# A change to a kernel

A Trainium2 kernel in raw Bass. Each change is traced through the code before it is run; then its result is given, and at the end why.

## The inputs

From the reference program:

~~~python
kernel_name = 'mk_conv_seq_d4_conv_nchw1024_f5b9f1'
~~~

The reference program's inputs, by name, type and shape:

~~~text
x: float32 [2, 1024, 64, 64]
L0_conv_w1: float32 [256, 1024, 1, 1]
L0_conv_g1: float32 [256]
L0_conv_b1: float32 [256]
L0_conv_m1: float32 [256]
L0_conv_v1: float32 [256]
L0_conv_w_off: float32 [18, 256, 3, 3]
L0_conv_b_off: float32 [18]
L0_conv_w2: float32 [256, 256, 3, 3]
L0_conv_g2: float32 [256]
L0_conv_b2: float32 [256]
L0_conv_m2: float32 [256]
L0_conv_v2: float32 [256]
L0_conv_w3: float32 [1024, 256, 1, 1]
L0_conv_g3: float32 [1024]
L0_conv_b3: float32 [1024]
L0_conv_m3: float32 [1024]
L0_conv_v3: float32 [1024]
L1_conv_w1: float32 [256, 1024, 1, 1]
L1_conv_w2: float32 [256, 256, 3, 3]
L1_conv_w3: float32 [1024, 256, 1, 1]
L1_conv_scale1: float32 [256]
L1_conv_bias1: float32 [256]
L1_conv_scale2: float32 [256]
L1_conv_bias2: float32 [256]
L1_conv_scale3: float32 [1024]
L1_conv_bias3: float32 [1024]
L2_conv_w1: float32 [256, 1024, 1, 1]
L2_conv_gn1_scale: float32 [256]
L2_conv_gn1_bias: float32 [256]
L2_conv_w_off: float32 [27, 256, 3, 3]
L2_conv_b_off: float32 [27]
L2_conv_w2: float32 [256, 256, 3, 3]
L2_conv_gn2_scale: float32 [256]
L2_conv_gn2_bias: float32 [256]
L2_conv_w3: float32 [1024, 256, 1, 1]
L2_conv_gn3_scale: float32 [1024]
L2_conv_gn3_bias: float32 [1024]
L3_conv_w_conv1: float32 [256, 1024]
L3_conv_bn1_s: float32 [256]
L3_conv_bn1_b: float32 [256]
L3_conv_wq: float32 [256, 256]
L3_conv_bnq_s: float32 [256]
L3_conv_bnq_b: float32 [256]
L3_conv_wk: float32 [256, 256]
L3_conv_bnk_s: float32 [256]
L3_conv_bnk_b: float32 [256]
L3_conv_wv: float32 [256, 256]
L3_conv_bnv_s: float32 [256]
L3_conv_bnv_b: float32 [256]
L3_conv_pos_h: float32 [256, 3, 1]
L3_conv_pos_w: float32 [256, 1, 3]
L3_conv_bnatt_s: float32 [256]
L3_conv_bnatt_b: float32 [256]
L3_conv_w_conv3: float32 [1024, 256]
L3_conv_bn3_s: float32 [1024]
L3_conv_bn3_b: float32 [1024]
~~~

## The kernel

This version passes the check below. Parts that the changes do not touch are left out, as marked.

~~~python
from contextlib import ExitStack, contextmanager
import numpy as np
import concourse.bass as bass
from concourse import mybir
ALU = mybir.AluOpType
ACT = mybir.ActivationFunctionType
AX = mybir.AxisListType
F32 = mybir.dt.float32
U32 = mybir.dt.uint32
ds = bass.ds
P = 128
NB = 2
CIN, CB = 1024, 256
KI, KB = CIN // P, CB // P
H = W = 64
FR = H + 2
PIX = H * W
TP = 512
RT = TP // W
NT = PIX // TP
SUB = TP // P
NSUB = NT * SUB
TAPS = 9
# ... lines 24 to 26 left out
HEADS, HD = 32, 8
HG = P // HD
# ... lines 29 to 32 left out
NOFF = {0: 18, 2: 27}
PARAMS = [("L0_g1", KB), ("L0_b1", KB), ("L0_m1", KB), ("L0_v1", KB),
# ... lines 35 to 43 left out
COLUMN, NPAR = {}, 0
for _name, _n in PARAMS:
# ... lines 46 to 61 stand in the diff
        sems = {}
        def sem(name):
            if name not in sems:
                sems[name] = ctx.enter_context(nc.semaphore(name))
            return sems[name]
        def settle(e):
            e.sem_inc(sem(f"settled_{e.engine.name}"), 1)
        @contextmanager
        def pairs(e, n=NT):
            settle(e)
            with e.Fori(0, n // 2) as i:
                yield i * 2
# ... lines 74 to 83 left out
        def tile_of(a, b, t):
            return a[b].rearrange("(k p) n -> p k n", p=P)[:, :, ds(t * TP, TP)]
        hp = sb("hp", [P, KB, FR, FR])
        hq = sb("hq", [P, KB, FR, FR])
# ... lines 88 to 90 left out
        woffs = sb("woffs", [P, TAPS, KB, 27])
        wqkvs = sb("wqkvs", [P, 3, KB, CB])
        X = [sb("X0", [P, KI, TP]), sb("X1", [P, KI, TP])]
        mid = sb("mid", [P, KB, TP])
        arena = sb("arena", [P, 10592])
# ... lines 96 to 108 stand in the diff
        coefw = sb("coefw", [P, 2, 4, UNITS])
        idxw = sb("idxw", [P, 2, UNITS], U32)
        stats = sb("stats", [P, KI, NT, 6])
# ... lines 112 to 118 stand in the diff
        def view(t, at, *shape):
            n = int(np.prod(shape))
            v = t[:, at:at + n]
            if len(shape) == 2:
                return v.rearrange("p (a b) -> p a b", a=shape[0])
            if len(shape) == 3:
                return v.rearrange("p (a b c) -> p a b c", a=shape[0], b=shape[1])
# ... lines 126 to 132 stand in the diff
        ring = view(arena, 0, RING, 4, CB)
        samp = view(arena, RING * 1024, 2, SUB, CB)
        sampT = view(arena, RING * 1024 + 2048, 2, KB, TP)
        qb = view(arena, 0, KB, PIX)
        lg = view(arena, 8192, SUB, KB * TAPS * HG)
        acc_v = view(arena, 8192 + 1152, KB, TP)
# ... lines 139 to 144 stand in the diff
        acc_ps = ps[:, 6:8, :].rearrange("p a (s c) -> p (a s) c", c=CB)
# ... lines 146 to 148 left out
        DER = {1: (0, KB), 2: (4, KB), 3: (8, KI)}
# ... lines 150 to 152 left out
        def inner(frame, c, t):
            return frame[:, c, ds(t * RT + 1, RT), 1:W + 1]
        def shifted(frame, c, t, tap):
            return frame[:, c, ds(t * RT + tap // 3, RT), tap % 3:tap % 3 + W]
        def rows(ap):
            return ap.rearrange("p (r w) -> p r w", w=W)
# ... lines 159 to 163 left out
        def sbias(key, m):
            s, b = SCALE_BIAS[key]
            return col(s, m), col(b, m)
        TAIL3 = {"C0": lambda m: bn0(3, m), "D": lambda m: sbias("L1_3", m),
                 "H": lambda m: sbias("bn3", m)}
# ... lines 169 to 183 stand in the diff
            sp.dma_start(tab.rearrange("(p r n) -> p r n", p=P, r=17),
                         arena[:, 0:n17].rearrange("p (a n) -> p a n", a=1).broadcast_to([P, 17, n17]))\
# ... lines 186 to 217 left out
            with sp.Fori(0, NB) as b:
                sp.dma_start(w1s[:, :, :], w1[0]).then_inc(sem("w_A"), 16)
                load_tiles(x, b, "A_ld", lambda g0, u: sp.wait_ge(sem("A_mm"), g0 * 2 + 2 * u + 6))
                sp.dma_start(woffs[:, :, :, 0:18], woff[0]).then_inc(sem("w_B0"), 16)
                sp.dma_start(w2s[:, :, :, :], w2[0]).then_inc(sem("w_C0"), 16)
                sp.dma_start(w3s[:, :, :], w3[0]).then_inc(sem("w_C0"), 16)
                sp.wait_ge(sem("A_mm"), b * (2 * NT) + 2 * NT + 4)
# ... lines 225 to 231 stand in the diff
                sp.wait_ge(sem("C0_c1"), b * (2 * NT) + 2 * NT)
                sp.dma_start(w2s[:, :, :, :], w2[1]).then_inc(sem("w_D"), 16)
                sp.dma_start(w3s[:, :, :], w3[1]).then_inc(sem("w_D"), 16)
                sp.dma_start(w1s[:, :, :], w1[2]).then_inc(sem("w_D"), 16)
# ... lines 236 to 255 left out
                        sp.wait_ge(sem("G_rs"), g0 * KI + u * KI + KI + 8)
# ... lines 257 to 261 left out
                sp.wait_ge(sem("G_rs"), b * (NT * KI) + (NT - 1) * KI + 8)
# ... lines 263 to 268 left out
        def _(pool):
# ... lines 270 to 278 left out
                    .then_inc(sem("s_inv"), 1)
# ... lines 280 to 291 stand in the diff
                for u in range(2):
                    pool.wait_ge(sem(bname + f"_st{u}"), b * (NT * 32) + NT * 32)
                with pairs(pool) as t0:
                    g0 = b * NT + t0
                    for u in range(2):
# ... lines 297 to 300 left out
                        for n in range(UNITS):
# ... lines 302 to 304 left out
                            nc.gpsimd.indirect_dma_start(
                                out=ring[:, n % RING, :, :].rearrange("p a b -> p (a b)"), out_offset=None,
                                in_=tab_rows,
# ... lines 308 to 313 stand in the diff
                gathers("C0", "B0", b)
                for i in (1, 2, 3):
# ... lines 316 to 323 left out
                    if i == 1:
# ... lines 325 to 349 stand in the diff
            pe.wait_ge(sem("s_const"), 16 * 8)
# ... lines 351 to 358 left out
            def conv3(m, bank, src):
                for c in range(KB):
# ... lines 361 to 367 stand in the diff
                        pe.wait_ge(sem(name + "_win"), g0 + u + 1)
                        pe.wait_ge(sem(name + "_tev"), g0 + u + 1)
                        for s in range(SUB):
# ... lines 371 to 388 stand in the diff
                    pe.wait_ge(sem(name + "_cmb"), g0 * UNITS + u * UNITS + 4 * k + 4 + 40)
# ... lines 390 to 394 left out
                    tr.then_inc(sem(name + "_tr"), 1)
                turn(0)
                for k in range(TAPS):
                    if k + 1 < TAPS:
                        turn(k + 1)
                    K = u * TAPS + k
                    pe.wait_ge(sem(name + "_ev"), g0 * TAPS + K + 3)
                    for c in range(KB):
                        for m in range(KB):
                            mm = pe.matmul(ps[:, 4 + m, :], w2s[:, k, c, m * P:(m + 1) * P],
# ... lines 405 to 416 stand in the diff
            def norm(i, b):
# ... lines 418 to 420 left out
                    .then_inc(sem("N_pe"), 1)
# ... lines 422 to 427 stand in the diff
                with pairs(pe) as t0:
                    g0 = b * NT + t0
                    for u in range(2):
                        pe.wait_ge(sem(f"A_ld{u}"), g0 * 8 + 16)
                        pe.wait_ge(sem("A_ev"), g0 * 2 + 2 * u + 2)
# ... lines 433 to 439 stand in the diff
                with pairs(pe) as t0:
# ... lines 441 to 450 left out
                with pairs(pe) as t0:
                    g0 = b * NT + t0
                    for u in range(2):
# ... lines 454 to 460 left out
                        mm.then_inc(sem("D_mm"), 2)
                        tail("D", g0, u, g0 * 2 + u * 2 + 4, True)
                        pe.wait_ge(sem("D_ev"), g0 * 2 + u * 2 + 2)
                        pe.wait_ge(sem("D_bs"), g0 * 2 + u * 2 + 2)
# ... lines 465 to 471 stand in the diff
                with pairs(pe) as t0:
# ... lines 473 to 485 left out
                            pe.wait_ge(sem("F_bs"), g0 * KI + u * KI + m + 1)
# ... lines 487 to 491 left out
                with pairs(pe) as t0:
                    g0 = b * NT + t0
                    for u in range(2):
# ... lines 495 to 497 left out
                        for j in range(3):
                            for m in range(KB):
# ... lines 500 to 502 left out
                                    pe.wait_ge(sem("G_vev"), g0 * 2 + u * 2 + m + 1)
# ... lines 504 to 506 left out
                                mm.then_inc(sem("G_qk"), 1)
# ... lines 508 to 548 stand in the diff
            act.wait_ge(sem("s_der"), 3)
            act.wait_ge(sem("s_pads"), 2)
            def turn_b(name, b):
# ... lines 552 to 558 stand in the diff
                                tt[:, u, 2 * i:2 * i + 2, :].rearrange("p s c -> p (s c)"),
                                ps[:, 2 * u + i, :], ACT.Copy)
                        last.then_inc(sem(name + "_tev"), 1)
            def deform(name, g0, u):
                def turned(k):
                    K = u * TAPS + k
                    act.wait_ge(sem(name + "_tr"), g0 * TAPS + K + 3)
# ... lines 566 to 570 left out
                for k in range(TAPS):
# ... lines 572 to 581 left out
# ... lines 582 to 601 stand in the diff
                    for u in range(2):
                        act.wait_ge(sem("A_mm"), g0 * 2 + 2 * u + 6)
# ... lines 604 to 612 left out
                        act.wait_ge(sem("C0_mm"), g0 * TAPS + u * TAPS + TAPS + 2)
# ... lines 614 to 647 left out
                        act.wait_ge(sem("C2_mm"), g0 * TAPS + u * TAPS + TAPS + 2)
# ... lines 649 to 665 left out
                with pairs(act) as t0:
                    g0 = b * NT + t0
                    for u in range(2):
# ... lines 669 to 674 left out
                        for j in range(2):
                            for m in range(KB):
                                act.wait_ge(sem("G_qk"), g0 * 6 + u * 6 + 2 * j + m + 1)
                                s, t = sbias(("bnq", "bnk")[j], m)
                                dst = inner(hp, m, t0 + u) if j else rows(qb[:, m, ds((t0 + u) * TP, TP)])
# ... lines 680 to 708 stand in the diff
            nc.vector.memset(arena[:, 0:TABLE // (P * 17)], 0.0).then_inc(sem("s_zero"), 1)
            nc.vector.memset(hp[:, :, :, :], 0.0).then_inc(sem("s_pads"), 1)
            nc.vector.memset(hq[:, :, :, :], 0.0).then_inc(sem("s_pads"), 1)
# ... lines 712 to 717 left out
            for i in (1, 2, 3):
# ... lines 719 to 727 left out
                nc.vector.tensor_tensor(der[:, at + n:at + 2 * n], par[:, bb:bb + n],
                                        der[:, at + n:at + 2 * n], ALU.subtract).then_inc(sem("s_der"), 1)
            for c in range(KB):
# ... lines 731 to 741 stand in the diff
# ... lines 742 to 746 left out
                dve.wait_ge(sem(name + "_of"), b * NT + NT + 2)
# ... lines 748 to 774 left out
            def offsets(name, li, n, b):
# ... lines 776 to 786 stand in the diff
                    .then_inc(sem(name + "_cst"), 1)
                dve.wait_ge(sem(name + "_cst"), g0 + u + 1)
                for n0 in range(0, UNITS, 2):
                    k = n0 // SUB
                    K = u * TAPS + k
                    for j in (1, 2, 3):
                        for n in (n0, n0 + 1):
# ... lines 794 to 802 left out
                            if j == 3 and n % SUB == 0:
                                dve.wait_ge(sem(name + "_tr"), g0 * TAPS + K + 1)
                            dst = acc_ps[:, n % 4, :] if j < 3 else samp[:, K % 2, s, :]
                            nc.vector.scalar_tensor_tensor(
                                dst, ring[:, n % RING, j, :],
# ... lines 808 to 819 stand in the diff
# ... lines 820 to 844 left out
            def tile_stats(read, banks, name, g0, t, u, n):
                for m in range(n):
# ... lines 847 to 852 stand in the diff
                with pairs(dve) as t0:
# ... lines 854 to 863 left out
                dve.wait_ge(sem("D_bs"), b * (2 * NT) + 2 * NT + 2)
# ... lines 865 to 880 left out
                dve.wait_ge(sem("F_bs"), b * (KI * NT) + KI * NT + 8)
                norm(3, b)
                dve.wait_ge(sem("N_st"), b * 3 + 3)
                with pairs(dve) as t0:
                    g0 = b * NT + t0
                    for u in range(2):
# ... lines 887 to 891 left out
                                .then_inc(sem("G_rs"), 1)
                        for m in range(KB):
                            dve.wait_ge(sem("G_qk"), g0 * 6 + u * 6 + 4 + m + 1)
                            s, t = sbias("bnv", m)
                            nc.vector.tensor_scalar(inner(hq, m, t0 + u), rows(ps[:, 6 + m, :]), s, t,
# ... lines 897 to 957 stand in the diff
    a = {k: np.asarray(v) for k, v in inputs.items()}
# ... lines 959 to 970 left out
    order0 = [2 * k for k in range(TAPS)] + [2 * k + 1 for k in range(TAPS)]
    order2 = list(range(TAPS, 2 * TAPS)) + list(range(TAPS)) + list(range(2 * TAPS, 3 * TAPS))
    par = np.concatenate([channels(a[n.replace("_", "_conv_", 1)]) for n, _ in PARAMS], axis=1)
# ... lines 974 to 980 stand in the diff
    gx = p[:, None, None] % W + tap % 3 - 1 + 0 * sub[None, :, None]
    grid = np.stack([gy, gx], axis=1).reshape(P, 2, NSUB * TAPS)
    arrays = {
# ... lines 984 to 987 left out
# ... lines 988 to 998 stand in the diff
# ... lines 999 to 1004 left out
# ... lines 1005 to 1010 stand in the diff
~~~

## The check

Each version is built for the chip and then run in the instruction-level simulator with its race detector on. The run must end, and the outputs must be finite and agree with the reference within bounds. A version can fail by a data race, a semaphore race, a deadlock, NaN or inf, wrong values, a read of memory that it has not written, or a refusal by the build. The simulator fills memory that was never written with NaN and refuses most reads of bytes that still belong to an earlier tile. The race detector takes semaphore waits and drains, with what follows from them, as order. Queue order serves between TensorE's matmuls and transposes, except in the row-tile case below; on another engine it does not order a compute instruction's write after an earlier compute instruction's read, whatever the distance. It also counts as data races, when nothing orders them, two engines on one PSUM bank and 32-partition quadrant, reads included; two matmuls from different row tiles of one tiling mode into one bank and quadrant; and two Pool instructions in which different Q7 cores both read or both write the same 16 partitions, the cores being counted from each operand's start partition. A wait on an engine's compute instruction covers its earlier compute instructions. Most reads of SBUF or PSUM bytes last written under another tensor's name are refused, padding included.

## Change 1, to the kernel above

~~~diff
--- before.py
+++ after.py
@@ -46,16 +46,16 @@
     COLUMN[_name] = (NPAR, _n)
     NPAR += _n
 PRIMED = {
-    "tensor": {"A_mm": 4, "B0_pe": 2, "B2_pe": 2, "C0_tr": 2, "C0_mm": 2, "C2_tr": 2, "C2_mm": 2,
+    "tensor": {"A_mm": 4, "B0_tr": 2, "B2_tr": 2, "C0_tr": 2, "C0_mm": 2, "C2_tr": 2, "C2_mm": 2,
                "D_c3": 8, "H_lg": 4, "H_br": 4},
     "scalar": {"A_ev": 4, "B0_tev": 2, "B2_tev": 2, "C0_ev": 2, "C2_ev": 2, "C0_h": 2, "C2_d": 2,
                "D_mid": 2, "D_ev": 2, "F_ev": 8, "G_mid": 2, "G_qev": 4, "H_mid": 2},
     "vector": {"B0_of": 2, "B2_of": 2, "C0_cmb": 40, "C2_cmb": 40, "C0_rs": 8, "C2_bs": 2,
-               "D_rs": 8, "D_bs": 2, "F_bs": 8, "G_rs": 8, "G_vev": 2, "H_rs": 8, "H_pv": 4},
-    "gpsimd": {"H_ac": 4},
+               "D_rs": 8, "D_bs": 2, "F_bs": 8, "G_rs": 8, "G_vev": 2, "H_rs": 8, "H_pv": 4, "H_sub": 4},
+    "gpsimd": {"H_ac": 2},
     "sync": {"B0_ttf": 2, "B2_ttf": 2, "F_xf": 2},
 }
-def build(nc, x, w1, w2, w3, woff, boff, wqkv, params, pos, ident_d, headsel_d, gmat_d, grid_d, out):
+def build(nc, x, w1, w2, w3, woff, boff, wqkv, params, pos, ident_d, headstrip_d, gmat_d, grid_d, out):
     with ExitStack() as ctx:
         def sb(name, shape, dt=F32):
             return ctx.enter_context(nc.sbuf_tensor(name, shape, dt))
@@ -96,13 +96,12 @@
         par = sb("par", [P, NPAR])
         der = sb("der", [P, 40])
         ident = sb("ident", [P, P])
-        headsel = sb("headsel", [P, HG])
+        headstrip = sb("headstrip", [P, 2 * P - HG])
         gmat = sb("gmat", [P, 2, P])
         grid = sb("grid", [P, 2, NSUB * TAPS])
-        boffs = sb("boffs", [P, 2, 27])
+        boffs = sb("boffs", [32, 2])
         posc = sb("posc", [P, KB, 6])
         posk = sb("posk", [P, KB, TAPS])
-        possel = sb("possel", [P, KB, TAPS, HG])
         half = sb("half", [P, 1])
         coef = sb("coef", [P, 4, NSUB * TAPS])
         idxf = sb("idxf", [P, NSUB * TAPS])
@@ -112,7 +111,7 @@
         mv = sb("mv", [P, KI, 2])
         gnt = sb("gnt", [P, 5, KI])
         gns = sb("gns", [P, 2, KI])
-        qs = sb("qs", [P, KB, TP])
+        spare = sb("spare", [P, KB, TP])
         mx = sb("mx", [P, SUB, 2 * HG])
         smx = sb("smx", [P, SUB, 2 * HG])
         rmx = sb("rmx", [P, SUB, 2 * HG])
@@ -126,7 +125,7 @@
             if len(shape) == 4:
                 return v.rearrange("p (a b c d) -> p a b c d", a=shape[0], b=shape[1], c=shape[2])
             return v
-        win = view(arena, 0, 2 * 3, KB, (RT + 2) * W)
+        win = view(arena, 0, 2, KB, TP)
         tt = view(arena, 7680, 2, SUB, CB)
         offs = view(arena, 9728, NSUB, 27)
         tmp = view(arena, 0, 9, NSUB * TAPS)
@@ -139,6 +138,7 @@
         wide = w1s[:, :, :].rearrange("p k o -> p (k o)").rearrange("p (r s c) -> p r s c", r=4, s=SUB)
         w2flat = w2s[:, :, :, :].rearrange("p a b c -> p (a b c)")
         ytile = w2flat[:, 0:KI * TP].rearrange("p (k n) -> p k n", k=KI)
+        logit = [spare[:, 0, :], spare[:, 1, :], w2flat[0:2 * HG, 8 * TP:9 * TP]]
         kprod = w2flat[:, 0:4 * TP].rearrange("p (k n) -> p k n", k=4)
         vprod = w2flat[:, 4 * TP:8 * TP].rearrange("p (k n) -> p k n", k=4)
         ps = ctx.enter_context(nc.psum_tensor("ps", [P, 8, TP], F32))
@@ -169,15 +169,27 @@
         GN = {1: (KB, 0, "L2_gn1"), 2: (KB, 0, "L2_gn2"), 3: (KI, 1, "L2_gn3")}
         GN_STEPS = 4
         COEF_STEPS = {"B0": 17, "B2": 20}
+        def taps(ap):
+            return ap.rearrange("p (k h) -> p k h", k=TAPS)
+        def taps_last(ap):
+            return ap.rearrange("p (k h) -> p h k", k=TAPS)
+        def heads(ap, s):
+            return ap[:, s, :].rearrange("p (a h) -> p a h", a=1).broadcast_to([P, TAPS, HEADS])
+        def attention(e, b, first, step):
+            first(b * NT, 0, 0)
+            with pairs(e, NT - 2) as t0:
+                for u in range(2):
+                    step(b * NT + t0 + u, t0 + u, u, True)
+            step(b * NT + (NT - 2), NT - 2, 0, True)
+            step(b * NT + (NT - 1), NT - 1, 1, False)
         block = ctx.enter_context(nc.Block())
         @block.sync
         def _(sp):
             prime(sp, "sync")
-            for dst, src in ((par[:, :], params), (ident[:, :], ident_d), (headsel[:, :], headsel_d),
+            for dst, src in ((par[:, :], params), (ident[:, :], ident_d), (headstrip[:, :], headstrip_d),
                              (gmat[:, :, :], gmat_d), (grid[:, :, :], grid_d),
                              (posc[:, :, :], pos),
-                             (boffs[:, 0, 0:18], boff[0].partition_broadcast(P)),
-                             (boffs[:, 1, 0:27], boff[2].partition_broadcast(P))):
+                             (boffs[0:18, 0:1], boff[0]), (boffs[0:27, 1:2], boff[2])):
                 sp.dma_start(dst, src).then_inc(sem("s_const"), 16)
             sp.wait_ge(sem("s_zero"), 1)
             n17 = TABLE // (P * 17)
@@ -225,7 +237,7 @@
                 sp.dma_start(w1s[:, :, :], w1[1]).then_inc(sem("w_C0"), 16)
                 sp.wait_ge(sem("s_tabz"), 16)
                 store_table("B0", b)
-                sp.wait_ge(sem("B0_pe"), b * NT + NT + 2)
+                sp.wait_ge(sem("B0_cm"), b * NT + NT)
                 sp.dma_start(woffs[:, :, :, :], woff[2]).then_inc(sem("w_B2"), 16)
                 load_tiles(x, b, "C0_ld", stored("C0_xst", "C0_c1"))
                 all_stored("C0_xst", b)
@@ -280,12 +292,9 @@
             def windows(name, frame, b):
                 with pairs(pool) as t0:
                     for u in range(2):
-                        pool.wait_ge(sem(name + "_pe"), b * NT + t0 + u + 1)
-                        for dx in range(3):
-                            for c in range(KB):
-                                last = nc.gpsimd.tensor_copy(
-                                    rows(win[:, 3 * u + dx, c, :]),
-                                    frame[:, c, ds((t0 + u) * RT, RT + 2), dx:dx + W])
+                        pool.wait_ge(sem(name + "_tr"), b * NT + t0 + u + 1)
+                        for c in range(KB):
+                            last = nc.gpsimd.tensor_copy(rows(win[:, u, c, :]), inner(frame, c, t0 + u))
                         last.then_inc(sem(name + "_win"), 1)
             def gathers(name, bname, b):
                 pool.wait_ge(sem(bname + "_ch"), b * COEF_STEPS[bname] + COEF_STEPS[bname])
@@ -308,6 +317,21 @@
                                 in_offset=bass.IndirectOffsetOnAxis(
                                     ap=idxw[:, u, s * TAPS + k:s * TAPS + k + 1], axis=1))\
                                 .then_inc(sem(name + f"_g{n % RING}"), 16)
+            def first(g, t, u):
+                for s in range(SUB):
+                    pool.wait_ge(sem("H_rc"), g * 4 + s + 1)
+                    nc.gpsimd.tensor_tensor(taps(lg[:, s, :]), taps(lg[:, s, :]), heads(rmx, s), ALU.mult)\
+                        .then_inc(sem("H_at"), 1)
+            def step(g, t, u, more):
+                for k in range(1, TAPS):
+                    for c in range(KB):
+                        i = (k - 1) * KB + c
+                        pool.wait_ge(sem("H_pv"), g * 18 + k * KB + c + 1 + 4)
+                        pool.wait_ge(sem("H_ac"), g * 16 + i + 1)
+                        nc.gpsimd.tensor_tensor(acc_v[:, c, :], acc_v[:, c, :],
+                                                vprod[:, i % 4, :], ALU.add).then_inc(sem("H_ac"), 1)
+                if more:
+                    first(g + 1, t + 1, 1 - u)
             with pool.Fori(0, NB) as b:
                 pool.wait_ge(sem("A_ev"), b * (2 * NT) + 2 * NT + 4)
                 windows("B0", hp, b)
@@ -325,25 +349,7 @@
                         pool.wait_ge(sem("N1_ok"), b + 1)
                 pool.wait_ge(sem("G_qev"), b * (4 * NT) + 4 * NT + 4)
                 pool.wait_ge(sem("G_vev"), b * (2 * NT) + 2 * NT + 2)
-                with pairs(pool) as t0:
-                    g0 = b * NT + t0
-                    for u in range(2):
-                        t, pj = t0 + u, 0
-                        pool.wait_ge(sem("H_qs"), g0 + u + 1)
-                        for j in range(KB * TAPS):
-                            if j % 3 != 2:
-                                continue
-                            c, k = divmod(j, TAPS)
-                            pool.wait_ge(sem("H_lg"), g0 * 18 + u * 18 + j + 1)
-                            nc.gpsimd.tensor_tensor(rows(kprod[:, (u * 18 + j) % 4, :]), shifted(hp, c, t, k),
-                                                    rows(qs[:, c, :]), ALU.mult).then_inc(sem("H_pp"), 1)
-                        for c in range(KB):
-                            for k in range(1, TAPS):
-                                i = c * (TAPS - 1) + k - 1
-                                pool.wait_ge(sem("H_pv"), g0 * 18 + u * 18 + c * TAPS + k + 5)
-                                pool.wait_ge(sem("H_ac"), g0 * 16 + u * 16 + i + 4)
-                                nc.gpsimd.tensor_tensor(acc_v[:, c, :], acc_v[:, c, :],
-                                                        vprod[:, i % 4, :], ALU.add).then_inc(sem("H_ac"), 1)
+                attention(pool, b, first, step)
         @block.tensor
         def _(pe):
             prime(pe, "tensor")
@@ -361,7 +367,15 @@
                     mm = pe.matmul(ps[:, bank, :], w3s[:, c, m * P:(m + 1) * P], src(c),
                                    start=(c == 0), stop=(c == KB - 1))
                 return mm
-            def phase_b(name, n, b):
+            def phase_b(name, frame, n, b):
+                def turn_offsets(g0, u):
+                    pe.wait_ge(sem(name + "_ot"), g0 + u + 1)
+                    pe.wait_ge(sem(name + "_of"), g0 + u + 1)
+                    settle(pe)
+                    for s in range(SUB):
+                        tr = pe.transpose(ps[:, 6 + u, s * 32:s * 32 + n],
+                                          spare[0:n, u, s * P:(s + 1) * P], ident[0:n, 0:n])
+                    tr.then_inc(sem(name + "_pe"), 1)
                 with pairs(pe) as t0:
                     g0 = b * NT + t0
                     for u in range(2):
@@ -371,18 +385,17 @@
                             for c in range(KB):
                                 tr = pe.transpose(
                                     ps[:, 2 * u + s // 2, (s % 2) * CB + c * P:(s % 2) * CB + (c + 1) * P],
-                                    win[:, 3 * u + 1, c, (1 + 2 * s) * W:(3 + 2 * s) * W], ident[:, :])
+                                    win[:, u, c, s * P:(s + 1) * P], ident[:, :])
                         tr.then_inc(sem(name + "_tr"), 1)
-                        pe.wait_ge(sem(name + "_of"), g0 + u + 1)
-                        for s in range(SUB):
-                            for k in range(TAPS):
-                                for c in range(KB):
-                                    mm = pe.matmul(
-                                        ps[:, 4 + u, s * 32:s * 32 + n],
-                                        win[:, 3 * u + k % 3, c, (2 * s + k // 3) * W:(2 * s + k // 3 + 2) * W],
-                                        woffs[:, k, c, 0:n], start=(k == 0 and c == 0),
-                                        stop=(k == TAPS - 1 and c == KB - 1))
-                        mm.then_inc(sem(name + "_pe"), 1)
+                        if u == 1:
+                            turn_offsets(g0, 0)
+                        for k in range(TAPS):
+                            for c in range(KB):
+                                mm = pe.matmul(ps[0:n, 4 + u, :], woffs[:, k, c, 0:n],
+                                               shifted(frame, c, t0 + u, k), start=(k == 0 and c == 0),
+                                               stop=(k == TAPS - 1 and c == KB - 1))
+                        mm.then_inc(sem(name + "_cm"), 1)
+                    turn_offsets(g0, 1)
             def deform(name, g0, u):
                 def turn(k):
                     K = u * TAPS + k
@@ -405,12 +418,12 @@
                                            sampT[:, K % 2, c, :], start=(k == 0 and c == 0),
                                            stop=(k == TAPS - 1 and c == KB - 1))
                     mm.then_inc(sem(name + "_mm"), 1)
-            def tail(name, g0, u, mid_count, banks_busy):
+            def tail(name, g0, u, mid_count, banks_busy, banks=(0, 1, 2, 3)):
                 pe.wait_ge(sem(name + "_mid"), mid_count)
                 for m in range(KI):
                     if m >= 4 or banks_busy:
                         pe.wait_ge(sem(name + "_rs"), g0 * KI + u * KI + m + 5)
-                    conv3(m, m % 4, lambda c: mid[:, c, :]).then_inc(sem(name + "_c3"), 1)
+                    conv3(m, banks[m % 4], lambda c: mid[:, c, :]).then_inc(sem(name + "_c3"), 1)
             def next_conv1(name, g0, u, bank):
                 conv1(X[u], bank, lambda k: pe.wait_ge(sem(name + "_xo"), g0 * KI + u * KI + k + 1))\
                     .then_inc(sem(name + "_c1"), 2)
@@ -422,6 +435,43 @@
                 pe.wait_ge(sem("N_sp"), b * 3 + i)
                 pe.matmul(ps[:, 1, 0:n], gmat[:, which, :], gnt[:, 0, 0:n], start=True, stop=True)\
                     .then_inc(sem("N_pe"), 1)
+            def logits(g, u, j):
+                k, c = divmod(j, KB)
+                m = 2 * HG if k == TAPS - 1 else P
+                at = P - HG - (k % 4) * 2 * HG - c * HG
+                if j == 0:
+                    pe.wait_ge(sem("H_sub"), g * 4 + 4)
+                pe.wait_ge(sem("H_pd"), g * 18 + j + 1)
+                pe.matmul(ps[0:m, k // 4, :], headstrip[:, at:at + m], kprod[:, (u * 18 + j) % 4, :],
+                          start=(k % 4 == 0 and c == 0), stop=(c == KB - 1 and (k % 4 == 3 or k == TAPS - 1)))\
+                    .then_inc(sem("H_lg"), 1)
+            def turn_logits(g):
+                pe.wait_ge(sem("H_lt"), g * 3 + 3)
+                for s in range(SUB):
+                    for i in range(3):
+                        m = P if i < 2 else 2 * HG
+                        tr = pe.transpose(ps[:, s, i * P:i * P + m], logit[i][0:m, s * P:(s + 1) * P],
+                                          ident[0:m, 0:m])
+                    tr.then_inc(sem("H_px"), 1)
+            def first(g, t, u):
+                for j in range(KB * TAPS):
+                    logits(g, u, j)
+                turn_logits(g)
+            def step(g, t, u, more):
+                pe.wait_ge(sem("H_rs"), g * KI + 8)
+                for j in range(KB * TAPS):
+                    if more:
+                        logits(g + 1, 1 - u, j)
+                    J = u * 18 + j
+                    pe.wait_ge(sem("H_wd"), g * 18 + j + 1)
+                    pe.wait_ge(sem("H_pv"), g * 18 + j + 1)
+                    for s in range(SUB):
+                        tr = pe.transpose(ps[:, 4 + J % 4, s * P:(s + 1) * P],
+                                          wide[:, J % 4, s, :], ident[:, :])
+                    tr.then_inc(sem("H_br"), 1)
+                if more:
+                    turn_logits(g + 1)
+                tail("H", g, 0, g * 2 + 4, False, (4, 5, 6, 7))
             with pe.Fori(0, NB) as b:
                 pe.wait_ge(sem("w_A"), b * 16 + 16)
                 pe.wait_ge(sem("H_rs"), b * (NT * KI) + 8)
@@ -433,7 +483,7 @@
                         conv1(X[u], 2 * u).then_inc(sem("A_mm"), 2)
                 pe.wait_ge(sem("w_B0"), b * 16 + 16)
                 pe.wait_ge(sem("A_ev"), b * (2 * NT) + 2 * NT + 4)
-                phase_b("B0", NOFF[0], b)
+                phase_b("B0", hp, NOFF[0], b)
                 pe.wait_ge(sem("w_C0"), b * 48 + 48)
                 pe.wait_ge(sem("B0_tev"), b * NT + NT + 2)
                 pe.wait_ge(sem("B0_of"), b * NT + NT + 2)
@@ -465,7 +515,7 @@
                         next_conv1("D", g0, u, 6)
                 norm(1, b)
                 pe.wait_ge(sem("w_B2"), b * 16 + 16)
-                phase_b("B2", NOFF[2], b)
+                phase_b("B2", hq, NOFF[2], b)
                 pe.wait_ge(sem("w_C2"), b * 16 + 16)
                 pe.wait_ge(sem("B2_tev"), b * NT + NT + 2)
                 pe.wait_ge(sem("B2_of"), b * NT + NT + 2)
@@ -508,41 +558,7 @@
                 pe.wait_ge(sem("w_H"), b * 16 + 16)
                 pe.wait_ge(sem("G_qev"), b * (4 * NT) + 4 * NT + 4)
                 pe.wait_ge(sem("G_vev"), b * (2 * NT) + 2 * NT + 2)
-                pe.wait_ge(sem("s_possel"), KB * TAPS)
-                with pairs(pe) as t0:
-                    g0 = b * NT + t0
-                    for u in range(2):
-                        pe.wait_ge(sem("H_qs"), g0 + u + 1)
-                        pe.wait_ge(sem("H_rs"), g0 * KI + u * KI + 8)
-                        for c in range(KB):
-                            for s in range(SUB):
-                                pe.matmul(ps[:, s, c * TAPS * HG:(c + 1) * TAPS * HG],
-                                          qs[:, c, s * P:(s + 1) * P],
-                                          possel[:, c, :, :].rearrange("p k h -> p (k h)"),
-                                          start=(c == 0), stop=False, skip_group_check=True)
-                        pd = pp = 0
-                        for j in range(KB * TAPS):
-                            if j % 3 == 2:
-                                pp += 1
-                                pe.wait_ge(sem("H_pp"), g0 * 6 + u * 6 + pp)
-                            else:
-                                pd += 1
-                                pe.wait_ge(sem("H_pd"), g0 * 12 + u * 12 + pd)
-                            for s in range(SUB):
-                                mm = pe.matmul(ps[:, s, j * HG:(j + 1) * HG],
-                                               kprod[:, (u * 18 + j) % 4, s * P:(s + 1) * P],
-                                               headsel[:, :], start=False, stop=(j == KB * TAPS - 1),
-                                               skip_group_check=True)
-                            mm.then_inc(sem("H_lg"), 1)
-                        for j in range(KB * TAPS):
-                            J = u * 18 + j
-                            pe.wait_ge(sem("H_wd"), g0 * 18 + J + 1)
-                            pe.wait_ge(sem("H_pv"), g0 * 18 + J + 1)
-                            for s in range(SUB):
-                                tr = pe.transpose(ps[:, 4 + J % 4, s * P:(s + 1) * P],
-                                                  wide[:, J % 4, s, :], ident[:, :])
-                            tr.then_inc(sem("H_br"), 1)
-                        tail("H", g0, u, g0 * 2 + u * 2 + 4, False)
+                attention(pe, b, first, step)
         @block.scalar
         def _(act):
             prime(act, "scalar")
@@ -552,7 +568,7 @@
                 with pairs(act) as t0:
                     g0 = b * NT + t0
                     for u in range(2):
-                        act.wait_ge(sem(name + "_tr"), g0 + u + 1)
+                        act.wait_ge(sem(name + "_tr"), g0 + u + 3)
                         act.wait_ge(sem(name + "_ttf"), g0 + u + 1)
                         for i in range(2):
                             last = nc.scalar.activation(
@@ -582,20 +598,54 @@
                     if k:
                         turned(k - 1)
                 turned(TAPS - 1)
-            def finish(name, g0, u, dst, b, t):
+            def finish(name, g0, u, dst, b, t, buf=None):
+                X_ = X[u if buf is None else buf]
                 for m in range(KI):
                     act.wait_ge(sem(name + "_rs"), g0 * KI + u * KI + m + 9)
                     bias = TAIL3[name](m)[1] if name != "G" else gns[:, 1, m:m + 1]
-                    nc.scalar.activation(X[u][:, m, :], X[u][:, m, :], ACT.Relu, bias=bias)\
+                    nc.scalar.activation(X_[:, m, :], X_[:, m, :], ACT.Relu, bias=bias)\
                         .then_inc(sem(name + "_xo"), 1)
                 act.wait_ge(sem(name + "_xo"), g0 * KI + u * KI + KI)
-                act.dma_start(tile_of(dst, b, t), X[u][:, :, :]).then_inc(sem(name + f"_xst{u}"), 16)
+                act.dma_start(tile_of(dst, b, t), X_[:, :, :])\
+                    .then_inc(sem(name + f"_xst{u if buf is None else buf}"), 16)
             def normalise(i, frame, b):
                 act.wait_ge(sem("N_st"), b * 3 + i)
                 for c in range(KB):
                     last = nc.scalar.activation(frame[:, c, 1:H + 1, 1:W + 1], frame[:, c, 1:H + 1, 1:W + 1],
                                                 ACT.Relu, bias=gns[:, 1, c:c + 1], scale=gns[:, 0, c:c + 1])
                 last.then_inc(sem(f"N{i}_ok"), 1)
+            def keep_logits(g, i):
+                act.wait_ge(sem("H_lg"), g * 18 + min(8 * i + 8, 18) + 4)
+                m = P if i < 2 else 2 * HG
+                nc.scalar.activation(logit[i], ps[0:m, i, :], ACT.Copy).then_inc(sem("H_lt"), 1)
+            def exps(g):
+                for s in range(SUB):
+                    act.wait_ge(sem("H_sub"), g * 4 + s + 1 + 4)
+                    nc.scalar.activation(lg[:, s, :], lg[:, s, :], ACT.Exp).then_inc(sem("H_ex"), 1)
+            def first(g, t, u, b):
+                for i in range(3):
+                    keep_logits(g, i)
+                exps(g)
+            def step(g, t, u, more, b):
+                act.wait_ge(sem("H_at"), g * 4 + 4)
+                for j in range(KB * TAPS):
+                    act.wait_ge(sem("H_br"), g * 18 + j + 1)
+                    nc.scalar.activation(
+                        wide[:, (u * 18 + j) % 4, :, :].rearrange("p s (h d) -> p s h d", d=HD),
+                        lg[:, :, j * HG:(j + 1) * HG].rearrange("p s (h a) -> p s h a", a=1)
+                        .broadcast_to([P, SUB, HG, HD]), ACT.Copy).then_inc(sem("H_wd"), 1)
+                    if more and j % 8 == 1 and j > 8:
+                        keep_logits(g + 1, j // 8 - 1)
+                if more:
+                    keep_logits(g + 1, 2)
+                for c in range(KB):
+                    act.wait_ge(sem("H_ac"), g * 16 + 14 + c + 1 + 2)
+                    s, t_ = sbias("bnatt", c)
+                    nc.scalar.activation(mid[:, c, :], acc_v[:, c, :], ACT.Relu, bias=t_, scale=s)\
+                        .then_inc(sem("H_mid"), 1)
+                if more:
+                    exps(g + 1)
+                finish("H", g, 0, out, b, t, u)
             with act.Fori(0, NB) as b:
                 with pairs(act) as t0:
                     g0 = b * NT + t0
@@ -680,29 +730,7 @@
                                 nc.scalar.activation(dst, rows(ps[:, 2 + 2 * j + m, :]), ACT.Relu,
                                                      bias=t, scale=s).then_inc(sem("G_qev"), 1)
                 act.wait_ge(sem("G_qev"), b * (4 * NT) + 4 * NT + 4)
-                with pairs(act) as t0:
-                    g0 = b * NT + t0
-                    for u in range(2):
-                        act.wait_ge(sem("H_lg"), g0 * 18 + u * 18 + 4)
-                        nc.scalar.activation(qs[:, :, :], qb[:, :, ds((t0 + u) * TP, TP)], ACT.Copy)\
-                            .then_inc(sem("H_qs"), 1)
-                        for s in range(SUB):
-                            act.wait_ge(sem("H_sub"), g0 * 4 + u * 4 + s + 1)
-                            nc.scalar.activation(lg[:, s, :], lg[:, s, :], ACT.Exp).then_inc(sem("H_ex"), 1)
-                        act.wait_ge(sem("H_at"), g0 * 4 + u * 4 + 4)
-                        for j in range(KB * TAPS):
-                            J = u * 18 + j
-                            act.wait_ge(sem("H_br"), g0 * 18 + J + 1)
-                            nc.scalar.activation(
-                                wide[:, J % 4, :, :].rearrange("p s (h d) -> p s h d", d=HD),
-                                lg[:, :, j * HG:(j + 1) * HG].rearrange("p s (h a) -> p s h a", a=1)
-                                .broadcast_to([P, SUB, HG, HD]), ACT.Copy).then_inc(sem("H_wd"), 1)
-                        for c in range(KB):
-                            act.wait_ge(sem("H_ac"), g0 * 16 + u * 16 + 8 * c + 8 + 4)
-                            s, t = sbias("bnatt", c)
-                            nc.scalar.activation(mid[:, c, :], acc_v[:, c, :], ACT.Relu, bias=t, scale=s)\
-                                .then_inc(sem("H_mid"), 1)
-                        finish("H", g0, u, out, b, t0 + u)
+                attention(act, b, lambda g, t, u: first(g, t, u, b), lambda g, t, u, more: step(g, t, u, more, b))
         @block.vector
         def _(dve):
             prime(dve, "vector")
@@ -731,11 +759,6 @@
                 for i in range(3):
                     nc.vector.tensor_scalar(posk[:, c, 3 * i:3 * i + 3], posc[:, c, 3:6],
                                             posc[:, c, i:i + 1], None, ALU.add).then_inc(sem("s_posk"), 1)
-            dve.wait_ge(sem("s_posk"), 3 * KB)
-            for c in range(KB):
-                for k in range(TAPS):
-                    nc.vector.tensor_scalar(possel[:, c, k, :], headsel[:, :], posk[:, c, k:k + 1], None,
-                                            ALU.mult).then_inc(sem("s_possel"), 1)
             def coefficients(name, n, b):
                 count = [0]
                 def link(ins):
@@ -776,11 +799,13 @@
                 with pairs(dve) as t0:
                     g0 = b * NT + t0
                     for u in range(2):
-                        dve.wait_ge(sem(name + "_pe"), g0 + u + 3)
-                        nc.vector.tensor_tensor(
+                        dve.wait_ge(sem(name + "_cm"), g0 + u + 1)
+                        nc.vector.tensor_scalar(spare[0:n, u, :], ps[0:n, 4 + u, :], boffs[0:n, li:li + 1],
+                                                None, ALU.add).then_inc(sem(name + "_ot"), 1)
+                        dve.wait_ge(sem(name + "_pe"), g0 + u + 1)
+                        nc.vector.tensor_copy(
                             offs[:, ds((t0 + u) * SUB, SUB), 0:n],
-                            ps[:, 4 + u, 0:SUB * 32].rearrange("p (s n) -> p s n", n=32)[:, :, 0:n],
-                            boffs[:, li:li + 1, 0:n].broadcast_to([P, SUB, n]), ALU.add)\
+                            ps[:, 6 + u, 0:SUB * 32].rearrange("p (s n) -> p s n", n=32)[:, :, 0:n])\
                             .then_inc(sem(name + "_of"), 1)
             def deform(name, bname, g0, t, u):
                 nc.vector.tensor_copy(coefw[:, u, :, :], coef[:, :, ds(t * UNITS, UNITS)])\
@@ -808,12 +833,16 @@
                                 coefw[:, u, j, s * TAPS + k:s * TAPS + k + 1], acc_ps[:, n % 4, :],
                                 ALU.mult, ALU.add)\
                                 .then_inc(sem(name + ("_ch2" if j < 3 else "_cmb")), 1)
-            def residual(name, g0, u):
-                dve.wait_ge(sem(name + f"_ld{u}"), g0 * 8 + 16)
-                for m in range(KI):
+            def residual(name, g0, u, ms=range(KI), buf=None):
+                X_, bank = (X[u], 0) if buf is None else (X[buf], 4)
+                if ms[0] == 0 and buf is None:
+                    dve.wait_ge(sem(name + f"_ld{u}"), g0 * 8 + 16)
+                elif ms[0] == 0:
+                    dve.wait_ge(sem(name + f"_ld{buf}"), (g0 - buf) * 8 + 16)
+                for m in ms:
                     dve.wait_ge(sem(name + "_c3"), g0 * KI + u * KI + m + 1 + (8 if name == "D" else 0))
-                    nc.vector.scalar_tensor_tensor(X[u][:, m, :], ps[:, m % 4, :], TAIL3[name](m)[0],
-                                                   X[u][:, m, :], ALU.mult, ALU.add)\
+                    nc.vector.scalar_tensor_tensor(X_[:, m, :], ps[:, bank + m % 4, :], TAIL3[name](m)[0],
+                                                   X_[:, m, :], ALU.mult, ALU.add)\
                         .then_inc(sem(name + "_rs"), 1)
             def norm(i, b):
                 n, _, params_of = GN[i]
@@ -847,6 +876,58 @@
                     dve.wait_ge(sem(read), (g0 + u) * n + m + 1 + PRIMED["scalar"][read])
                     nc.vector.bn_stats(stats[:, m, ds(t, 1), :].rearrange("p a s -> p (a s)"),
                                        ps[:, banks + m, :]).then_inc(sem(name + "_bs"), 1)
+            def product(g, t, u, j):
+                k, c = divmod(j, KB)
+                dve.wait_ge(sem("H_lg"), g * 18 + j + 1)
+                nc.vector.scalar_tensor_tensor(
+                    rows(kprod[:, (u * 18 + j) % 4, :]), shifted(hp, c, t, k), posk[:, c, k:k + 1],
+                    rows(qb[:, c, ds(t * TP, TP)]), ALU.add, ALU.mult).then_inc(sem("H_pd"), 1)
+            def weigh(g, t, u, j):
+                k, c = divmod(j, KB)
+                dve.wait_ge(sem("H_br"), g * 18 + j + 1 + 4)
+                if k == 0:
+                    dve.wait_ge(sem("H_mid"), g * 2 + c + 1)
+                    dst = acc_v[:, c, :]
+                else:
+                    i = (k - 1) * KB + c
+                    dve.wait_ge(sem("H_ac"), g * 16 + max(i - 3, 0) + 2)
+                    dst = vprod[:, i % 4, :]
+                nc.vector.tensor_tensor(rows(dst), rows(ps[:, 4 + (u * 18 + j) % 4, :]),
+                                        shifted(hq, c, t, k), ALU.mult).then_inc(sem("H_pv"), 1)
+            def less_max(g):
+                for s in range(SUB):
+                    dve.wait_ge(sem("H_px"), g * 4 + s + 1)
+                    nc.vector.tensor_reduce(mx[:, s, :], taps_last(ps[:, s, 0:TAPS * HEADS]), AX.X, ALU.max)\
+                        .then_inc(sem("H_ch"), 1)
+                for s in range(SUB):
+                    dve.wait_ge(sem("H_ch"), g * 8 + s + 1)
+                    nc.vector.tensor_tensor(taps(lg[:, s, :]), taps(ps[:, s, 0:TAPS * HEADS]),
+                                            heads(mx, s), ALU.subtract).then_inc(sem("H_sub"), 1)
+            def sums(g):
+                for s in range(SUB):
+                    dve.wait_ge(sem("H_ex"), g * 4 + s + 1)
+                    nc.vector.tensor_reduce(smx[:, s, :], taps_last(lg[:, s, :]), AX.X, ALU.add)\
+                        .then_inc(sem("H_ch"), 1)
+                for s in range(SUB):
+                    dve.wait_ge(sem("H_ch"), g * 8 + 4 + s + 1)
+                    nc.vector.reciprocal(rmx[:, s, :], smx[:, s, :]).then_inc(sem("H_rc"), 1)
+            def first(g, t, u):
+                for j in range(KB * TAPS):
+                    product(g, t, u, j)
+                less_max(g)
+                sums(g)
+            def step(g, t, u, more):
+                for j in range(KB * TAPS + 1):
+                    if more and j < KB * TAPS:
+                        product(g + 1, t + 1, 1 - u, j)
+                    if j:
+                        weigh(g, t, u, j - 1)
+                if more:
+                    less_max(g + 1)
+                residual("H", g, 0, range(0, 4), u)
+                if more:
+                    sums(g + 1)
+                residual("H", g, 0, range(4, KI), u)
             with dve.Fori(0, NB) as b:
                 offsets("B0", 0, NOFF[0], b)
                 coefficients("B0", NOFF[0], b)
@@ -897,61 +978,7 @@
                                                     ALU.mult, ALU.add).then_inc(sem("G_vev"), 1)
                 dve.wait_ge(sem("G_qev"), b * (4 * NT) + 4 * NT + 4)
                 dve.wait_ge(sem("G_vev"), b * (2 * NT) + 2 * NT + 2)
-                with pairs(dve) as t0:
-                    g0 = b * NT + t0
-                    for u in range(2):
-                        t = t0 + u
-                        dve.wait_ge(sem("H_qs"), g0 + u + 1)
-                        for j in range(KB * TAPS):
-                            if j % 3 == 2:
-                                continue
-                            c, k = divmod(j, TAPS)
-                            dve.wait_ge(sem("H_lg"), g0 * 18 + u * 18 + j + 1)
-                            nc.vector.tensor_tensor(rows(kprod[:, (u * 18 + j) % 4, :]), shifted(hp, c, t, k),
-                                                    rows(qs[:, c, :]), ALU.mult).then_inc(sem("H_pd"), 1)
-                        def taps_last(ap):
-                            return ap.rearrange("p (c k h) -> p c h k", c=KB, k=TAPS)
-                        def heads(ap, s):
-                            return ap[:, s, :].rearrange("p (c a h) -> p c a h", c=KB, a=1)\
-                                .broadcast_to([P, KB, TAPS, HG])
-                        def taps(ap):
-                            return ap.rearrange("p (c k h) -> p c k h", c=KB, k=TAPS)
-                        c12 = g0 * 12 + u * 12
-                        dve.wait_ge(sem("H_lg"), g0 * 18 + u * 18 + 22)
-                        for s in range(SUB):
-                            nc.vector.tensor_reduce(mx[:, s, :].rearrange("p (c h) -> p c h", c=KB),
-                                                    taps_last(ps[:, s, 0:KB * TAPS * HG]), AX.X, ALU.max)\
-                                .then_inc(sem("H_ch"), 1)
-                        for s in range(SUB):
-                            dve.wait_ge(sem("H_ch"), c12 + s + 1)
-                            nc.vector.tensor_tensor(taps(lg[:, s, :]), taps(ps[:, s, 0:KB * TAPS * HG]),
-                                                    heads(mx, s), ALU.subtract).then_inc(sem("H_sub"), 1)
-                        for s in range(SUB):
-                            dve.wait_ge(sem("H_ex"), g0 * 4 + u * 4 + s + 1)
-                            nc.vector.tensor_reduce(smx[:, s, :].rearrange("p (c h) -> p c h", c=KB),
-                                                    taps_last(lg[:, s, :]), AX.X, ALU.add)\
-                                .then_inc(sem("H_ch"), 1)
-                        for s in range(SUB):
-                            dve.wait_ge(sem("H_ch"), c12 + 4 + s + 1)
-                            nc.vector.reciprocal(rmx[:, s, :], smx[:, s, :]).then_inc(sem("H_ch"), 1)
-                        for s in range(SUB):
-                            dve.wait_ge(sem("H_ch"), c12 + 8 + s + 1)
-                            nc.vector.tensor_tensor(taps(lg[:, s, :]), taps(lg[:, s, :]), heads(rmx, s),
-                                                    ALU.mult).then_inc(sem("H_at"), 1)
-                        for j in range(KB * TAPS):
-                            c, k = divmod(j, TAPS)
-                            J = u * 18 + j
-                            dve.wait_ge(sem("H_br"), g0 * 18 + J + 5)
-                            if k == 0:
-                                dve.wait_ge(sem("H_mid"), g0 * 2 + u * 2 + c + 1)
-                                dst = acc_v[:, c, :]
-                            else:
-                                i = c * (TAPS - 1) + k - 1
-                                dve.wait_ge(sem("H_ac"), g0 * 16 + u * 16 + i + 1)
-                                dst = vprod[:, i % 4, :]
-                            nc.vector.tensor_tensor(rows(dst), rows(ps[:, 4 + J % 4, :]),
-                                                    shifted(hq, c, t, k), ALU.mult).then_inc(sem("H_pv"), 1)
-                        residual("H", g0, u)
+                attention(dve, b, first, step)
 def kernel(**inputs):
     import concourse.bacc as bacc
     from concourse.bass_utils import run_bass_kernel_spmd
@@ -974,7 +1001,8 @@
     pos = np.concatenate([a["L3_conv_pos_h"].reshape(KB, P, 3), a["L3_conv_pos_w"].reshape(KB, P, 3)],
                          axis=2).transpose(1, 0, 2)
     p = np.arange(P)
-    headsel = (p[:, None] // HD == np.arange(HG)[None]).astype(np.float32)
+    headstrip = np.zeros((P, 2 * P - HG), np.float32)
+    headstrip[p, P - HG + p // HD] = 1
     gmat = np.stack([(p[:, None] // n == p[None] // n) / n for n in (CB // 32, CIN // 32)], axis=1)
     sub, tap = np.arange(NSUB), np.arange(TAPS)
     gy = 2 * sub[None, :, None] + p[:, None, None] // W + tap // 3 - 1
@@ -988,11 +1016,11 @@
         "w3_0": conv3_w(a["L0_conv_w3"]), "w3_1": conv3_w(a["L1_conv_w3"]),
         "w3_2": conv3_w(a["L2_conv_w3"]), "w3_3": conv3_w(a["L3_conv_w_conv3"]),
         "woff_0": conv2_w(a["L0_conv_w_off"], order0), "woff_2": conv2_w(a["L2_conv_w_off"], order2),
-        "boff_0": a["L0_conv_b_off"][order0], "boff_2": a["L2_conv_b_off"][order2],
+        "boff_0": a["L0_conv_b_off"][order0][:, None], "boff_2": a["L2_conv_b_off"][order2][:, None],
         "wqkv": np.stack([a["L3_conv_" + n].reshape(CB, KB, P).transpose(2, 1, 0) for n in ("wq", "wk", "wv")],
                          axis=1),
         "params": par, "pos": pos,
-        "ident": np.eye(P, dtype=np.float32), "headsel": headsel,
+        "ident": np.eye(P, dtype=np.float32), "headstrip": headstrip,
         "gmat": gmat.astype(np.float32), "grid": grid.astype(np.float32),
     }
     nc = bacc.Bacc("TRN2", target_bir_lowering=False, num_devices=1)
@@ -1005,6 +1033,6 @@
     build(nc, ap["x"], [ap[f"w1_{i}"] for i in range(4)], [ap[f"w2_{i}"] for i in range(3)],
           [ap[f"w3_{i}"] for i in range(4)], {0: ap["woff_0"], 2: ap["woff_2"]},
           {0: ap["boff_0"], 2: ap["boff_2"]}, ap["wqkv"], ap["params"], ap["pos"], ap["ident"],
-          ap["headsel"], ap["gmat"], ap["grid"], out)
+          ap["headstrip"], ap["gmat"], ap["grid"], out)
     got = run_bass_kernel_spmd(nc, [feed], core_ids=[0])
     return got.results[0]["out_0"].reshape(NB, CIN, H, W)
~~~

### Trace

1. Hunks in order.
- PRIMED: `B*_pe` becomes `B*_tr` (2), `H_sub` 4 is added, `H_ac` goes 4 to 2.
- Buffers: `headstrip` [128,240], `boffs` [32,2], no `possel`, `qs` becomes `spare`, `win` shrinks to arena 0:2048, `logit` is `spare` plus `w2flat[0:32, 4096:4608]`.
- Helpers: `taps`, `heads`, `attention`.
- SP: `boffs` loads; the `woffs` reload waits on `B0_cm`.
- Pool: `windows` copies one interior; attention multiplies `lg` by `rmx` and accumulates `acc_v`.
- PE: `phase_b` convolves from the frame into banks 4/5 and transposes into 6/7; `tail` takes banks; attention is pipelined by one tile.
- ACT: `turn_b` waits +3; `finish` takes `buf`; new `keep_logits`, `exps`.
- DVE: `offsets`, `residual`, attention; `possel` and its wait are removed.
- Host: `headstrip`, `boff` columns.

2. Constants. The `s_const` loads are par, ident, headstrip, gmat, grid, posc and two `boffs`: 8, matching `16 * 8`. SBUF shrinks: `possel` gives back 1152 B, `headstrip` adds 896 B, `boffs` drops.

3. `win` reuse. Pool waits `B0_tr >= g+1`, primed 2. Tile 0 passes at once; tile 2 needs 3, so tile 0's transposes are done, and slot u is free. ACT's `g0 + u + 3` is two primes plus its own tile.

4. Does PE read the frame before it is ready or padded? B0 waits `A_ev` in full, and ACT had waited `s_pads`. B2 has no direct `N1_ok` wait on PE, but `pe.wait_ge(sem(name + "_win"), g0 + u + 1)` precedes each convolution and Pool waited `N1_ok` first. Later ACT frame writes follow PE results issued after the convolutions. `shifted` at tap k gives row k//3, column k%3, the same pixels as the old windows.

5. Banks 4 to 7 in B. Tile 0 fills bank 4, increments `B0_cm`; DVE writes `spare[0:18,0]` and increments `B0_ot`. PE reads it in `turn_offsets(g0, 0)` after tile 1's transposes. Tile 2's convolution into bank 4 follows that `_ot` wait, so DVE has finished reading bank 4. Bank 6 is reused under `_of >= g+1`, primed 2: tile g-2 is evacuated. DVE's rewrite of `spare[u]` follows its own earlier `_pe` wait. Tile 1 is turned after its convolution, and DVE needs only `_cm`: no cycle. For B2, banks 6/7 held D's outputs; `_win` through `N1_ok` follows ACT's `D_ev`, and `norm(1)` follows `D_bs`.

6. `woffs` reload: `B0_cm >= b*8+8`, unprimed, is the last convolution. The 18- or 27-row transposes all start at row 0, so no two different row tiles of one mode meet in a bank.

7. Logit arithmetic. `at = 112 - 32(k%4) - 16c` spans 0 to 112, and 112+128 = 240 fits. Column i is 32(k%4)+16c+head. Banks 0, 1, 2 take taps 0-3, 4-7, 8; each group starts at its first c=0 and stops at its last c=1. For k=8, m=32. The transposed row is k*32+head, which agrees with `taps` and with `lg[:, :, j*HG]` for j=2k+c. (k+pos)·q equals the former sum of two products.

8. Is `posk` read without the removed `s_posk` wait? DVE wrote it at setup; PE waits `B0_ot`, a later DVE instruction, and DVE then waits `B0_pe`. That closes the same-engine hazard, which the Trainium skill says the DRAIN after every DVE op alone does not.

9. `kprod` slots. Product j needs `H_lg >= 18g+j+1`, primed 4: logit j-4 is done. Slots run (18u+j)%4: tile 0 ends at slot 1, tile 1 starts at 2 and ends at 3, tile 2 starts at 0. Removing `H_qs` loses an ACT order, but `G_qev` in full covers the last printed ACT instruction before H, and `G_vev` covers PE's reads.

10. Banks 0-3 in H. Logits of g wait `H_sub >= 4g+4`, primed 4: all subtractions of g-1. ACT copies bank i at `H_lg` 8, 16, 18 plus 4. `turn_logits` waits `H_lt >= 3g+3`; DVE reads bank s after `H_px`. Could PE write a bank ACT is copying? After logit 7 PE moves to bank 1, after 15 to bank 2, and transposes wait for `H_lt`. Rewriting `logit` follows `H_lg` of the next tile, which covers the older transposes.

11. Weighing. `H_pv` is primed 4 and transposes wait 18g+j+1, so bank 4+J%4 is free. `vprod` at i waits `H_ac` 16g+max(i-3,0)+2: i=4 needs 16g+3, Pool operation 0. i=0 needs all of the previous tile. Pool waits 16g+i+1, meaning operation i-2, the same c. ACT's 16g+17+c means operations 14 and 15. First write of `acc_v` waits `H_mid >= 2g+c+1`.

12. Tail on banks 4-7. `H_mid >= 2g+4` implies both mids, hence Pool operation 15, hence every `H_pv`; DVE has left those banks. For m=4, `H_rs >= 8g+9` is residual 0. Next step's `H_rs >= 8(g+1)+8` is all residuals. `H_ld` uses (g-u)*8+16: tile 7 gives 64, four loads.

13. Shared `lg`. `less_max(g+1)` overwrites `lg` that ACT still expands? It follows weigh 17, whose `H_br` needs PE's wait on the 18th `H_wd`. `rmx` and `smx` rewrites lie behind the same chain through `H_at` and `H_rc`; `mx` behind `H_px`, which needs `H_sub`.

14. Deadlock in a middle step. PE: logit(g+1,j), transpose(g,j). DVE: product j, weigh j-1. ACT: wide j, bank copies after 9, 17 and the end. At each j the needed product precedes weigh j-1. Then `turn_logits` gets `H_lt`; DVE does `less_max`; ACT does mid, then `exps`; PE tail 0-3; DVE residuals 0-3; `sums` needs `H_ex`, issued before `finish`; then 4-7. Nothing circular. The last step skips the g+1 parts everywhere.

15. `H_ch` is 8 per tile: 8g+s+1, then 8g+4+s+1. `attention` runs t0 = 0, 2, 4, then 6 and 7, same order on four engines. In b=1, g starts at 8 and u at 0, with slots at 0.

16. Operand rules: Pool touches only SBUF; each DVE instruction has at most one PSUM tensor input; PE writes PSUM; 32-row `logit[2]` is written before its read. `H_xst` waits in SP are left out.

17. No fault follows from the printed lines. The riskiest access is the `lg` overwrite in `less_max(g+1)`, closed by weigh 17's `dve.wait_ge(sem("H_br"), g * 18 + j + 1 + 4)`. The forecast is a pass, with some doubt left for unseen lines.

Verdict before the run: it passes the check (chance of passing: 86 in 100).

### Result

The version passed the check.

## Why change 1 passed

A near version deadlocked:

~~~text
DeadlockException: Deadlock detected!
simulate(): machine quiescent with 11 timeline(s) still parked — deadlock:
  Core 0: PL waits for an instruction of its own.
  The program has branches, so an instruction said to be still to come may never run.
  Core 0: PL is stuck at I-1899 (TensorTensor, kernel.py:331): H_ac (Sem151) is 2 and must be >= 3. PL I-1899 (TensorTensor, kernel.py:331) would add 1, but PL is stuck at it; 63 more instructions would add to it.
[cut]
~~~

From that version to this one (the hunks that bear on the fault; 5 others are left out):

~~~diff
--- before.py
+++ after.py
@@ -328,5 +328,5 @@
                         i = (k - 1) * KB + c
                         pool.wait_ge(sem("H_pv"), g * 18 + k * KB + c + 1 + 4)
-                        pool.wait_ge(sem("H_ac"), g * 16 + i + 1 + 2)
+                        pool.wait_ge(sem("H_ac"), g * 16 + i + 1)
                         nc.gpsimd.tensor_tensor(acc_v[:, c, :], acc_v[:, c, :],
                                                 vprod[:, i % 4, :], ALU.add).then_inc(sem("H_ac"), 1)
~~~

The easiest place to break is the Pool engine's wait on its own semaphore before each accumulate into `acc_v`. `PRIMED` gives `H_ac` 2, and each add increments it by 1. Before add i of tile g, the count is therefore 2 + 16g + i once all earlier adds are done.

The passing line, `pool.wait_ge(sem("H_ac"), g * 16 + i + 1)`, asks for one less than that. It is met when add i-2 has finished. Since `i = (k - 1) * KB + c` with KB = 2, add i-2 is the previous add to the same `acc_v[:, c, :]`. The order is kept, and the first add asks for 1 against 2.

The near version had `g * 16 + i + 1 + 2`. Add 0 of tile 0 then needs 3, which only that add could supply. The message says the same: `H_ac (Sem151) is 2 and must be >= 3`, and I-1899 would add 1 but is stuck at it. The 63 further adders fit the four printed `step` bodies of 16 adds, less this one.

The deciding rule comes from the code and the message: a wait placed before an instruction must be satisfiable without that instruction's own increment. The +2 is right in ACT's wait, where the counted add belongs to another engine.

On a chip. No chip run of this version is shown, and a pass in the simulator leaves that open.

The trace in hindsight. The forecast was right. Step 11 decided it: "Pool waits 16g+i+1, meaning operation i-2, the same c" recounts correctly, as 16g+i+1 less 2 primes is 16g+i-1 finished adds, the last being i-2. It did not spell out add 0 of tile 0, which asks for 1 against 2, and step 14's deadlock walk left out Pool; the count in step 11 covers the first, and of the second only the `H_ac` waits. The pass settles the doubt about unseen lines for the simulator only. Step 9 rested partly on the last printed ACT instruction, and step 16 noted that the `H_xst` waits are left out.

To carry over. When a change alters a semaphore's priming count and an engine waits on its own increments, compute the first trip's wait against the primed value and check that no wait needs the increment of the instruction behind it.
